# A change to a kernel

A Trainium2 kernel in Tile for eight cores. Each change is traced through the code before it is run; then its result is given, and at the end why.

## The inputs

From the reference program:

~~~python
kernel_name = 'mk_vit_tower_cls_d1_tok_img768_r4_ffe6b0'
~~~

The reference program's inputs, by name, type and shape, before any split over the cores:

~~~text
x: bfloat16 [8, 3, 128, 128]
cls_tok: bfloat16 [1, 1, 192]
L0_tok_W: bfloat16 [768, 192]
L0_tok_b: bfloat16 [192]
L0_tok_positions: bfloat16 [1, 192, 14, 14]
L0_tok_cls_embedding: bfloat16 [1, 1, 192]
L0_attn_Wqr: bfloat16 [192, 192]
L0_attn_Wqi: bfloat16 [192, 192]
L0_attn_Wkr: bfloat16 [192, 192]
L0_attn_Wki: bfloat16 [192, 192]
L0_attn_Wv: bfloat16 [192, 192]
L0_ffn_attn_q: bfloat16 [4, 192, 768]
L0_ffn_attn_k: bfloat16 [4, 192, 768]
L0_ffn_attn_v: bfloat16 [4, 192, 768]
L0_ffn_attn_o: bfloat16 [4, 768, 192]
L0_ffn_ffn_wi: bfloat16 [4, 192, 768]
L0_ffn_ffn_wo: bfloat16 [4, 768, 192]
L0_ffn_ln1: bfloat16 [4, 192]
L0_ffn_ln2: bfloat16 [4, 192]
L0_ffn_ln_f: bfloat16 [192]
L0_ffn_rel_emb: bfloat16 [32, 12]
L0_ffn_gate_w: bfloat16 [2, 192, 8]
L0_ffn_moe_w1: bfloat16 [2, 8, 192, 768]
L0_ffn_moe_w2: bfloat16 [2, 8, 768, 192]
~~~

## The kernel

This version passes the check below.

~~~python
import ml_dtypes
import numpy as np
import concourse.bass as bass
from concourse import mybir
BF = mybir.dt.bfloat16
F32 = mybir.dt.float32
AF = mybir.ActivationFunctionType
OP = mybir.AluOpType
AX = mybir.AxisListType
ET = mybir.EngineType
N = 66
D = 192
H = 12
L = 4
E = 8
FF = 768
NEG_BUCKETS = [0, 1, 2, 3, 4, 5, 6, 7, 8, 8, 8, 8, 9, 9, 9, 9, 10, 10, 10, 10, 10, 10, 10] + [11] * 9 + [12] * 14 + [13] * 18 + [14] * 2
POS_BUCKETS = [0] + [b + 16 for b in NEG_BUCKETS[1:]]
def input_shard_spec():
    return {"x": (("core_a", "core_b", "hbm"), None, None, None)}
def _consts():
    oh = np.zeros((32, 262), np.float32)
    for i in range(131):
        d = i - 65
        b = POS_BUCKETS[d] if d >= 0 else NEG_BUCKETS[-d]
        oh[b, i] = 1.0
        oh[b, 131 + 130 - i] = 1.0
    c = np.zeros((128, 268), np.float32)
    c[:, 0:128] = np.eye(128)
    for j in range(N):
        c[j, 128 + N - 1 - j] = 1.0
    c[0, 194] = 1.0
    c[1, 195] = 1.0
    c[2, 196 : 194 + N] = 1.0
    c[0:N, 260:268] = np.arange(8)
    return c.astype(ml_dtypes.bfloat16), oh.astype(ml_dtypes.bfloat16)
def kernel(tc, ins, outs):
    nc = tc.nc
    out = outs[0]
    cst_np, oh_np = _consts()
    cst_d = nc.inline_tensor(cst_np, name="cst")
    oh_d = nc.inline_tensor(oh_np, name="oh")
    idf_d = nc.inline_tensor(np.eye(96, dtype=np.float32), name="idf")
    scr = nc.dram_tensor("bias_scr", [12, 262], BF)
    with (
        tc.tile_pool(name="w", bufs=1) as wp,
        tc.tile_pool(name="lw", bufs=3) as lwp,
        tc.tile_pool(name="mw", bufs=8) as mwp,
        tc.tile_pool(name="sb", bufs=2) as sp,
        tc.tile_pool(name="ph", bufs=1, space=bass.MemoryType.PSUM) as php,
        tc.tile_pool(name="pw", bufs=1, space=bass.MemoryType.PSUM) as pwp,
        tc.tile_pool(name="pa", bufs=6, space=bass.MemoryType.PSUM) as pap,
    ):
        with tc.manual_schedule(engines={ET.PE, ET.Activation, ET.DVE, ET.Pool, ET.SP}):
            mine = _body(tc, nc, ins, scr, cst_d, oh_d, idf_d, wp, lwp, mwp, sp, php, pwp, pap)
        every = mwp.tile([33, 8, 2 * D], BF, name="every", tag="w1")
        with tc.collective(replica_groups=[list(range(8))], shared_outs=[every[:]], sems=1) as cc:
            (recv,) = cc.sems
            inc = cc.remote_dma_broadcast_einops(every[:], mine[:], remote_sem=recv, repeat="R p f -> S p R f")
            cc.wait_inc(recv, inc, acquire=[every[:]])
        nc.sync.dma_start(out=out[:, :, :].rearrange("r (p s) f -> p r (s f)", s=2), in_=every[:])
def _body(tc, nc, ins, scr, cst_d, oh_d, idf_d, wp, lwp, mwp, sp, php, pwp, pap):
    V, S, G, T = nc.vector, nc.scalar, nc.gpsimd, nc.tensor
    def ps(shape, dt=F32):
        return pap.tile(shape, dt, name="pa", tag="pa")
    def wt(shape, name, dt=BF):
        return wp.tile(shape, dt, name=name)
    def st(shape, name, dt=F32):
        return sp.tile(shape, dt, name=name, tag=name)
    def mm(o, lhsT, rhs, start=False, stop=True):
        T.matmul(o, lhsT, rhs, start=start, stop=stop, skip_group_check=True)
    x2 = wt([96, 1032], "x2")
    xin = ins["x"]
    def load_x(r, c, eng):
        eng.dma_start(
            out=x2[r * 48 + c * 16 : r * 48 + (c + 1) * 16, 8 - 8 * r : 1032 - 8 * r].rearrange("p (a w) -> p a w", a=8),
            in_=xin[0, c, :, :].rearrange("(a i) w -> i a w", i=16),
        )
    wtok = wt([96, 8, D], "wtok")
    wtv = ins["L0_tok_W"][:, :].rearrange("(p r j) d -> r p j d", j=8, r=2)
    cst = wt([128, 268], "cst_sb")
    posf = wt([96, 2, 14, 14], "posf")
    rows = wt([3, D], "rows")
    relb = wt([32, H], "relb")
    oh = wt([32, 262], "oh_sb")
    lnr = wt([9, D], "lnr")
    idf = wt([96, 96], "idf_sb", F32)
    for c in range(3):
        load_x(0, c, nc.sync)
    for c in range(3):
        load_x(1, c, nc.scalar)
    nc.sync.dma_start(out=wtok[0:48], in_=wtv[0])
    nc.scalar.dma_start(out=wtok[48:96], in_=wtv[1])
    nc.sync.dma_start(out=cst[:], in_=cst_d[:])
    nc.scalar.dma_start(out=posf[:], in_=ins["L0_tok_positions"][0].rearrange("(c p) a b -> p c a b", p=96))
    aw = {}
    for i, nm in enumerate(("Wqr", "Wqi", "Wkr", "Wki", "Wv")):
        aw[nm] = wt([96, 2, D], "aw" + nm)
        (nc.sync, nc.scalar)[i == 1].dma_start(out=aw[nm][:], in_=ins["L0_attn_" + nm][:, :].rearrange("(c p) d -> p c d", p=96))
    S.preload_act_table_set("natural_log_exp_and_others")
    G.dma_start(out=rows[0:1, :], in_=ins["cls_tok"][0, :, :])
    G.dma_start(out=rows[1:2, :], in_=ins["L0_tok_cls_embedding"][0, :, :])
    G.dma_start(out=rows[2:3, :], in_=ins["L0_tok_b"][:].unsqueeze(0))
    G.dma_start(out=relb[:], in_=ins["L0_ffn_rel_emb"][:, :])
    G.dma_start(out=oh[:], in_=oh_d[:])
    G.dma_start(out=lnr[0:4, :], in_=ins["L0_ffn_ln1"][:, :])
    G.dma_start(out=lnr[4:8, :], in_=ins["L0_ffn_ln2"][:, :])
    G.dma_start(out=lnr[8:9, :], in_=ins["L0_ffn_ln_f"][:].unsqueeze(0))
    G.dma_start(out=idf[:], in_=idf_d[:])
    gw = {}
    for m in range(2):
        gw[2 * m + 1] = wt([96, 2, E], f"gw{m}")
        G.dma_start(out=gw[2 * m + 1][:], in_=ins["L0_ffn_gate_w"][m].rearrange("(c p) e -> p c e", p=96))
    wq, wk, wv, wo, wi, wf = [], [], [], [], [], []
    w1, w2 = {}, {}
    for l in range(L):
        for lst, nm, key in ((wq, "wq", "attn_q"), (wk, "wk", "attn_k"), (wv, "wv", "attn_v")):
            t = lwp.tile([96, 2, FF], BF, name=f"{nm}{l}", tag=nm)
            nc.sync.dma_start(out=t[:], in_=ins["L0_ffn_" + key][l].rearrange("(c p) f -> p c f", p=96))
            lst.append(t)
        t = lwp.tile([128, 6, D], BF, name=f"wo{l}", tag="wo")
        nc.sync.dma_start(out=t[:], in_=ins["L0_ffn_attn_o"][l].rearrange("(t p) d -> p t d", p=128))
        wo.append(t)
        t = lwp.tile([96, 2, FF], BF, name=f"wi{l}", tag="wi")
        nc.sync.dma_start(out=t[:], in_=ins["L0_ffn_ffn_wi"][l].rearrange("(c p) f -> p c f", p=96))
        wi.append(t)
        t = lwp.tile([128, 3, 2 * D], BF, name=f"wf{l}", tag="wf")
        nc.sync.dma_start(out=t[:], in_=ins["L0_ffn_ffn_wo"][l].rearrange("(t p s) d -> p t (s d)", p=128, s=2))
        wf.append(t)
        if l in (1, 3):
            m = l // 2
            w1[l], w2[l] = [], []
            for e in range(0, E, 2):
                a = mwp.tile([96, 2, 2, FF], BF, name=f"w1_{m}_{e}", tag="w1")
                b = mwp.tile([128, 2, 3, 2 * D], BF, name=f"w2_{m}_{e}", tag="w2")
                nc.sync.dma_start(out=a[:], in_=ins["L0_ffn_moe_w1"][m, e : e + 2].rearrange("e (c p) f -> p e c f", p=96))
                nc.sync.dma_start(out=b[:], in_=ins["L0_ffn_moe_w2"][m, e : e + 2].rearrange("e (t p s) d -> p e t (s d)", p=128, s=2))
                w1[l] += [a[:, 0], a[:, 1]]
                w2[l] += [b[:, 0], b[:, 1]]
    ident = cst[:, 0:128]
    i66 = cst[0:N, 0:N]
    i96 = cst[0:96, 0:96]
    anti = cst[0:N, 128 : 128 + N]
    sel = cst[0:3, 194 : 194 + N]
    ones = wt([96, 128], "ones")
    V.memset(ones[:], 1.0)
    epst = {}
    for e_ in (1e-5, 1e-6, 1e-11):
        t = wt([128, 1], f"eps{len(epst)}", F32)
        V.memset(t[:], e_)
        epst[e_] = t
    kbd4 = wt([128, 3, 4, N], "kbd4")
    V.memset(kbd4[:], 0.0)
    vm = wt([N, 2, 672], "vm")
    V.memset(vm[:], 0.0)
    ob = wt([N, 672], "ob")
    G.memset(ob[:], 0.0)
    G.memset(ob[:].rearrange("p (i w) -> p i w", w=112)[:, :, 0:16], 1.0)
    kbd, vbd = [], []
    for i in range(2):
        kbd.append(wt([128, 6, 2, N], f"kbd{i}"))
        vbd.append(wt([N, 6, 2, 128], f"vbd{i}"))
    G.memset(kbd[0][:], 0.0)
    G.memset(vbd[0][:], 0.0)
    e01 = wt([N, 2, 128], "e01")
    G.memset(e01[:], 0.0)
    G.memset(e01[:, 0, 0:64], 1.0)
    G.memset(e01[:, 1, 64:128], 1.0)
    posc = wt([96, 2, 14, 8], "posc")
    posr = wt([96, 2, 8, 8], "posr")
    pcv = posc[:].rearrange("p c a (b g) -> p (c a) b g", g=4)
    pfv = posf[:].rearrange("p c a (b g) -> p (c a) b g", g=7)
    V.tensor_copy(out=pcv[:, :, :, 0:1], in_=pfv[:, :, :, 0:1])
    V.tensor_copy(out=pcv[:, :, :, 1:4], in_=pfv[:, :, :, 1:6:2])
    psrc = posc[:].rearrange("p c (b a) g -> p (c b) a g", a=7)
    pdst = posr[:].rearrange("p c (b a) g -> p (c b) a g", a=4)
    V.tensor_copy(out=pdst[:, :, 0:1, :], in_=psrc[:, :, 0:1, :])
    V.tensor_copy(out=pdst[:, :, 1:4, :], in_=psrc[:, :, 1:6:2, :])
    hT0 = php.tile([96, 2, N], F32, name="hT", tag="hT")
    for j in range(8):
        for c in range(2):
            mm(hT0[:, c, 2:N], wtok[:, j, c * 96 : (c + 1) * 96], x2[:, 8 + j : 8 + j + 1009 : 16], start=(j == 0 and c == 0))
    for c in range(2):
        mm(hT0[:, c, 2:N], i96, posr[:, c].rearrange("p a b -> p (a b)"))
    for c in range(2):
        mm(hT0[:, c, :], rows[:, c * 96 : (c + 1) * 96], sel)
    wQ1 = wt([96, 2, H, 32], "wQ1")
    wQ2 = wt([96, 2, H, 32], "wQ2")
    wK1 = wt([96, 2, H, 32], "wK1")
    wVT = wt([96, 2, D], "wVT")
    def transp(nm):
        tp = ps([96, 2, D], BF)
        for c in range(2):
            for o in range(2):
                T.transpose(tp[:, c, o * 96 : (o + 1) * 96], aw[nm][:, o, c * 96 : (c + 1) * 96], i96)
        return tp, tp[:].rearrange("p c (h d) -> p c h d", d=16)
    def chain(ssum, parts, eps, scale, nm, cols=N):
        lg = st([parts, cols], "lg" + nm)
        S.activation(lg[:], ssum, AF.Ln, bias=epst[eps][0:parts, :], scale=scale)
        rs = st([parts, cols], "rs" + nm)
        S.activation(rs[:], lg[:], AF.Exp, scale=-0.5)
        return rs
    def mean_sub(hb, raw, dt, nm):
        ms = ps([96, N])
        for c in range(2):
            mm(ms[:], ones[:, 0:96], hb[:, c, :], start=(c == 0))
        hc = st([96, 2, N], "hc" + nm, dt)
        V.scalar_tensor_tensor(hc[:], ms[:].unsqueeze(1).to_broadcast([96, 2, N]), -1.0 / D, raw[:], op0=OP.mult, op1=OP.add)
        return hc
    def sumsq(sq):
        ss = ps([128, N])
        for c in range(2):
            mm(ss[:], ones[:], sq[:, c, :], start=(c == 0))
        return ss
    raw0 = sp.tile([96, 2, N], F32, name="raw0", tag="raw0", bufs=1)
    S.copy(raw0[:], hT0[:])
    hb = st([96, 2, N], "hb", BF)
    V.tensor_copy(out=hb[:], in_=hT0[:])
    tp, tpv = transp("Wqr")
    V.tensor_copy(out=wQ1[:, :, :, 0:16], in_=tpv)
    S.mul(wQ2[:, :, :, 16:32], tpv, -1.0)
    hcb = mean_sub(hb, raw0, BF, "a")
    sq = st([96, 2, N], "sq", BF)
    S.activation(sq[:], hcb[:], AF.Square)
    tp, tpv = transp("Wqi")
    V.tensor_copy(out=wQ1[:, :, :, 16:32], in_=tpv)
    S.copy(wQ2[:, :, :, 0:16], tpv)
    ss = ps([128, N])
    for c in range(2):
        mm(ss[:], ones[:], sq[:, c, :], start=(c == 0))
    ssc = ps([N, 1])
    for c in range(2):
        mm(ssc[:], sq[:, c, :], ones[:, 0:1], start=(c == 0))
    tpk, tpkv = transp("Wkr")
    V.tensor_copy(out=wK1[:, :, :, 0:16], in_=tpkv)
    rs = chain(ss[:], 128, 1e-5, 1.0 / D, "")
    rsc = chain(ssc[:], N, 1e-5, 1.0 / D, "c", 1)
    tpk, tpkv = transp("Wki")
    V.tensor_copy(out=wK1[:, :, :, 16:32], in_=tpkv)
    def proj(w, t, c):
        return w[:, c].rearrange("p h d -> p (h d)")[:, t * 128 : (t + 1) * 128]
    k1p = ps([128, 3, N])
    for t in range(3):
        for c in range(2):
            mm(k1p[:, t, :], proj(wK1, t, c), hcb[:, c, :], start=(t == 0 and c == 0))
    for i in range(4):
        sl = slice(i * 32, (i + 1) * 32)
        V.tensor_tensor(kbd4[sl, :, i, :], k1p[sl, :, :], rs[sl, :].unsqueeze(1).to_broadcast([32, 3, N]), op=OP.mult)
    q12p = ps([128, 6, N])
    for i, w in enumerate((wQ1, wQ2)):
        for t in range(3):
            for c in range(2):
                mm(q12p[:, i * 3 + t, :], proj(w, t, c), hcb[:, c, :], start=(i == 0 and t == 0 and c == 0))
    q12 = wt([128, 6, N], "q12")
    S.copy(q12[:], q12p[:])
    tp, _ = transp("Wv")
    S.copy(wVT[:], tp[:])
    lnw_f = wt([96, 2, 9], "lnw_f", F32)
    biasR = wt([N, H, N], "biasR")
    biasT = wt([N, H, N], "biasT")
    srp, sip, zt, szt = [], [], [], []
    parts = (((0, 0, 4), (1, 0, 2)), ((1, 2, 4), (2, 0, 4)))
    for g in range(2):
        pr = []
        for o in (0, 3):
            p_ = ps([N, 6, N])
            col = 0
            for t, a, b in parts[g]:
                mm(p_[:, col : col + b - a, :], q12[:, o + t, :], kbd4[:, t, a:b, :], start=(col == 0))
                col += b - a
            pr.append(p_)
        s1 = st([N, 6, N], "s1")
        S.activation(s1[:], pr[0][:], AF.Square, scale=rsc[:])
        s2 = st([N, 6, N], "s2")
        S.activation(s2[:], pr[1][:], AF.Square, scale=rsc[:])
        z = s1
        V.scalar_tensor_tensor(z[:].rearrange("p a b -> p (a b)"), s1[:].rearrange("p a b -> p (a b)"), 1.6e-17, s2[:].rearrange("p a b -> p (a b)"), op0=OP.max, op1=OP.add)
        zt.append((s1, s2))
        if g == 0:
            v0p = ps([N, D])
            for c in range(2):
                mm(v0p[:], hcb[:, c, :], wVT[:, c, :], start=(c == 0))
            for c in range(2):
                V.tensor_scalar_mul(
                    vm[:, c, :].rearrange("p (i w) -> p i w", w=112)[:, :, 0:16],
                    v0p[:, c * 96 : (c + 1) * 96].rearrange("p (i d) -> p i d", d=16),
                    rsc[:],
                )
    sds = []
    for g in range(2):
        sc, lz = zt[g]
        S.activation(lz[:], sc[:], AF.Ln, scale=0.0625)
        S.activation(sc[:], lz[:], AF.Exp, scale=0.5)
        mx = st([N, 6], "mx")
        V.tensor_reduce(mx[:], sc[:], axis=AX.X, op=OP.max)
        sd = st([N, 6, N], "sd", BF)
        V.tensor_tensor(sd[:], sc[:], mx[:].unsqueeze(2).to_broadcast([N, 6, N]), op=OP.subtract)
        sds.append(sd)
    tb_ps = ps([12, 262])
    T.matmul(tb_ps[:], relb[:], oh[:], start=True, stop=True)
    tb = wt([12, 262], "tb")
    V.tensor_copy(out=tb[:], in_=tb_ps[:])
    G.dma_start(out=scr[:, :], in_=tb[:])
    scr_t = scr[:, :].tensor
    G.dma_start(out=biasR[:], in_=bass.AP(scr_t, 0, [[1, N], [262, H], [1, N]]))
    G.dma_start(out=biasT[:], in_=bass.AP(scr_t, 131, [[1, N], [262, H], [1, N]]))
    G.memset(kbd[1][:], 0.0)
    G.memset(vbd[1][:], 0.0)
    lnp = ps([96, 2, 10], BF)
    for c in range(2):
        T.transpose(lnp[:, c, 0:9], lnr[:, c * 96 : (c + 1) * 96], ident[0:9, 0:9])
    V.tensor_copy(out=lnw_f[:], in_=lnp[:, :, 0:9])
    iota8 = wt([N, 8], "iota8", F32)
    V.tensor_copy(out=iota8[:], in_=cst[0:N, 260:268])
    h1 = wt([96, 2, N], "h1", F32)
    hb = st([96, 2, N], "hb", BF)
    for g in range(2):
        tq = ps([N, 6, N], BF)
        for j in range(6):
            T.transpose(tq[:, j, :], sds[g][:, j, :], i66)
        pt = st([N, 6, N], "pt", BF)
        S.activation(pt[:], tq[:], AF.Exp)
        sm = ps([96, N])
        for j in range(6):
            mm(sm[:], ob[:, j * 96 : (j + 1) * 96], pt[:, j, :], start=(j == 0))
        cx = ps([96, N])
        for j in range(6):
            mm(cx[:], vm[:, g, j * 96 : (j + 1) * 96], pt[:, j, :], start=(j == 0))
        lg = st([96, N], "lg0")
        S.activation(lg[:], sm[:], AF.Ln)
        rc = st([96, N], "rc0")
        S.activation(rc[:], lg[:], AF.Exp, scale=-1.0)
        cn = st([96, N], "cn0")
        V.tensor_tensor(cn[:], cx[:], rc[:], op=OP.mult)
        V.tensor_tensor(h1[:, g, :], cn[:], raw0[:, g, :], op=OP.add)
        V.tensor_copy(out=hb[:, g, :], in_=h1[:, g, :])
    hc = mean_sub(hb, h1, F32, "b")
    hT = php.tile([96, 2, N], F32, name="hT", tag="hT")
    hres = wt([96, 2, N], "hres", F32)
    def lnb(col):
        return lnw_f[:, :, col : col + 1].to_broadcast([96, 2, N])
    def bc(rs, n, parts=128):
        return rs[0:parts, :].unsqueeze(1).to_broadcast([parts, n, N])
    def up(w, nx, t, pst, n_, start):
        for c in range(2):
            mm(pst[:, n_, :], w[:, c, t * 128 : (t + 1) * 128], nx[:, c, :], start=(start and c == 0))
    def upf(w, nx, t, pst, n_, start):
        o = (t // 2) * 256 + t % 2
        for c in range(2):
            mm(pst[:, n_, :], w[:, c, o : o + 255 : 2], nx[:, c, :], start=(start and c == 0))
    def down(w, act, t, n_):
        for c in range(2):
            mm(hT[:, c, :], w[:, t, c * 96 : (c + 1) * 96], act[:, n_, :])
    def downf(w, act, t, n_):
        for c in range(2):
            o = (t % 2) * D + c * 96
            mm(hT[:, c, :], w[:, t // 2, o : o + 96], act[:, n_, :])
    for l in range(L):
        src = hc if l == 0 else hT
        kb, vb = kbd[l % 2], vbd[l % 2]
        hw = st([96, 2, N], "hw", BF)
        V.tensor_tensor(hw[:], src[:], lnb(l), op=OP.mult)
        sq = st([96, 2, N], "sq", BF)
        S.activation(sq[:], src[:], AF.Square)
        ss = ps([128, N])
        qp = ps([128, 6, N])
        kp = ps([128, 6, N])
        for t in range(3):
            up(wq[l], hw, t, qp, t, t == 0)
        for c in range(2):
            mm(ss[:], ones[:], sq[:, c, :], start=(c == 0))
        if l == 0:
            rs = chain(ss[:], 128, 1e-11, (1.0 + 1e-6) / D, "")
            rln = chain(ss[0:96, :], 96, 1e-5, 1.0 / D, "n")
        else:
            rs = chain(ss[:], 128, 1e-6, 1.0 / D, "")
        nx = st([96, 2, N], "nx", BF)
        G.tensor_tensor(nx[:], hw[:], bc(rs, 2, 96), op=OP.mult)
        if l == 0:
            G.tensor_tensor(hres[:], hc[:], bc(rln, 2, 96), op=OP.mult)
        for t in range(3):
            up(wk[l], hw, t, kp, t, t == 0)
        for t in range(3, 6):
            up(wq[l], hw, t, qp, t, False)
        for t in range(3, 6):
            up(wk[l], hw, t, kp, t, False)
        q = st([128, 6, N], "q", BF)
        for g in range(2):
            gs = slice(3 * g, 3 * g + 3)
            V.tensor_tensor(q[:, gs, :], qp[:, gs, :], bc(rs, 3), op=OP.mult)
            for hh in range(2):
                hs = slice(hh * 64, (hh + 1) * 64)
                V.tensor_tensor(kb[hs, gs, hh, :], kp[hs, gs, :], rs[hs, :].unsqueeze(1).to_broadcast([64, 3, N]), op=OP.mult)
        vps = [ps([N, 3, 2, 64]) for _ in range(2)]
        sps = [ps([N, 6, N])]
        mm(sps[0][:], anti, biasR[:, 0:6, :], start=True)
        def vproj(f):
            for c in range(2):
                mm(vps[f][:], nx[:, c, :], wv[l][:, c, f * 384 : (f + 1) * 384], start=(c == 0))
            S.copy(vb[:, f * 3 : (f + 1) * 3, 0, 0:64], vps[f][:, :, 0, :])
            S.copy(vb[:, f * 3 : (f + 1) * 3, 1, 64:128], vps[f][:, :, 1, :])
        vproj(0)
        for j in range(3):
            mm(sps[0][:, 2 * j : 2 * j + 2, :], q[:, j, :], kb[:, j])
        sps.append(ps([N, 6, N]))
        mm(sps[1][:], anti, biasR[:, 6:12, :], start=True)
        for j in range(3):
            mm(sps[1][:, 2 * j : 2 * j + 2, :], q[:, 3 + j, :], kb[:, 3 + j])
        ngs = []
        for g in range(2):
            ng = st([N, 6], "ng", BF)
            V.tensor_reduce(ng[:], sps[g][:], axis=AX.X, op=OP.max, negate=True)
            ngs.append(ng)
        stp = []
        for g in range(2):
            s_ = ps([N, 6, N])
            mm(s_[:], anti, biasT[:, g * 6 : (g + 1) * 6, :], start=True)
            for j in range(6):
                h = g * 6 + j
                mm(s_[:, j, :], kb[:, h // 2, h % 2, :], q[:, h // 2, :])
            stp.append(s_)
            if g == 0:
                vproj(1)
                for j in range(6):
                    mm(s_[:, j, :], ngs[0][:, j : j + 1].to_broadcast([N, N]), i66)
        for j in range(6):
            mm(stp[1][:, j, :], ngs[1][:, j : j + 1].to_broadcast([N, N]), i66)
        if l == 0:
            T.matmul(hT[:], idf[:], hres[:], start=True, stop=True, skip_group_check=True)
        pts = []
        for g in range(2):
            pt = st([N, 6, N], "pt", BF)
            S.activation(pt[:], stp[g][:], AF.Exp)
            pts.append(pt)
        cxs, css = [], []
        for g in range(2):
            pt = pts[g]
            sm = ps([128, 3, N])
            ptv = pt[:].rearrange("p (t a) q -> p t a q", a=2)
            for a in range(2):
                mm(sm[:], e01[:, a, :], ptv[:, :, a, :], start=(a == 0))
            cx = ps([128, 3, N])
            for j in range(6):
                h = g * 6 + j
                mm(cx[:, j // 2, :], vb[:, h // 2, h % 2, :], pt[:, j, :], start=(j == 0))
            lg = st([128, 3, N], "lg2")
            S.activation(lg[:], sm[:], AF.Ln)
            rc = st([128, 3, N], "rc2")
            S.activation(rc[:], lg[:], AF.Exp, scale=-1.0)
            cs = st([128, 3, N], "cs", BF)
            V.tensor_tensor(cs[:], cx[:], rc[:], op=OP.mult)
            css.append(cs)
        for g in range(2):
            for j in range(3):
                down(wo[l], css[g], g * 3 + j, j)
        moe = l in (1, 3)
        sq = st([96, 2, N], "sq", BF)
        S.activation(sq[:], hT[:], AF.Square)
        ha = st([128, 6, N], "ha", BF)
        if not moe:
            hw = st([96, 2, N], "hw", BF)
            V.tensor_tensor(hw[:], hT[:], lnb(4 + l), op=OP.mult)
            ss = ps([128, N])
            hps = [ps([128, 3, N]) for _ in range(2)]
            for t in range(3):
                upf(wi[l], hw, t, hps[0], t, t == 0)
            for c in range(2):
                mm(ss[:], ones[:], sq[:, c, :], start=(c == 0))
            rs = chain(ss[:], 128, 1e-6, 1.0 / D, "")
            for t in range(3):
                upf(wi[l], hw, 3 + t, hps[1], t, t == 0)
            for g in range(2):
                V.scalar_tensor_tensor(ha[:, 3 * g : 3 * g + 3, :], hps[g][:], 0.0, bc(rs, 3), op0=OP.max, op1=OP.mult)
            for t in range(6):
                downf(wf[l], ha, t, t)
            continue
        ss = ps([128, N])
        for c in range(2):
            mm(ss[:], ones[:], sq[:, c, :], start=(c == 0))
        rs = chain(ss[:], 128, 1e-6, 1.0 / D, "")
        S.preload_act_table_set("gelu_and_others")
        nx = st([96, 2, N], "nx", BF)
        for c in range(2):
            V.scalar_tensor_tensor(nx[:, c, :], hT[:, c, :], lnw_f[:, c, 4 + l : 5 + l], rs[0:96, :], op0=OP.mult, op1=OP.mult)
        gp = ps([N, E])
        for c in range(2):
            mm(gp[:], nx[:, c, :], gw[l][:, c, :], start=(c == 0))
        t8 = st([N, 8], "t8")
        V.max(t8[:], gp[:])
        ix = st([N, 8], "ix", mybir.dt.uint32)
        V.max_index(ix[:], t8[:], gp[:])
        hps = [ps([128, 3, N]) for _ in range(2)]
        for g in range(2):
            for t in range(3):
                upf(wi[l], nx, 3 * g + t, hps[g], t, t == 0)
        dl = st([N, 1], "dl")
        V.tensor_tensor(dl[:], t8[:, 0:1], t8[:, 1:2], op=OP.subtract)
        ixf = st([N, 2], "ixf")
        G.tensor_copy(out=ixf[:], in_=ix[:, 0:2])
        th = st([N, 1], "th")
        S.activation(th[:], dl[:], AF.Tanh, scale=0.5)
        V.tensor_scalar_max(ha[:, 0:3, :], hps[0][:], 0.0)
        g2 = st([N, 2], "g2")
        V.tensor_scalar(g2[:, 0:1], th[:], 0.5, 0.5, op0=OP.mult, op1=OP.add)
        V.tensor_scalar(g2[:, 1:2], th[:], -0.5, 0.5, op0=OP.mult, op1=OP.add)
        ca = st([N, E], "ca")
        V.tensor_scalar(ca[:], iota8[:], ixf[:, 0:1], g2[:, 0:1], op0=OP.is_equal, op1=OP.mult)
        cb = st([N, E], "cb")
        V.tensor_scalar(cb[:], iota8[:], ixf[:, 1:2], g2[:, 1:2], op0=OP.is_equal, op1=OP.mult)
        cw = st([N, E], "cw", BF)
        V.tensor_tensor(cw[:], ca[:], cb[:], op=OP.add)
        V.tensor_scalar_max(ha[:, 3:6, :], hps[1][:], 0.0)
        cwb = sp.tile([128, E, N], BF, name="cwb", tag="cwb", bufs=1)
        hes, ges = {}, {}
        def w1e(e):
            hp = ps([128, 6, N])
            for t in range(6):
                upf(w1[l][e], nx, t, hp, t, t == 0)
            ge = sp.tile([128, 6, N], BF, name="ge", tag="ge", bufs=4)
            S.activation(ge[:], hp[:], AF.Gelu)
            ges[e] = ge
        def w2e(e):
            gg = sp.tile([128, 6, N], BF, name="gg", tag="gg", bufs=3)
            V.tensor_tensor(gg[:], ges[e][:], cwb[:, e, :].unsqueeze(1).to_broadcast([128, 6, N]), op=OP.mult)
            for t in range(6):
                downf(w2[l][e], gg, t, t)
        w1e(0)
        w1e(1)
        for t in range(6):
            downf(wf[l], ha, t, t)
        for f in range(2):
            cp = ps([128, 4, N])
            for e in range(4):
                mm(cp[:, e, :], cw[:, f * 4 + e : f * 4 + e + 1].to_broadcast([N, 128]), i66, start=(e == 0))
            V.tensor_copy(out=cwb[:, f * 4 : f * 4 + 4, :], in_=cp[:])
        w1e(2)
        for e in range(E):
            w2e(e)
            if e + 3 < E:
                w1e(e + 3)
            if e + 3 == E - 1:
                S.preload_act_table_set("natural_log_exp_and_others")
    sq = st([96, 2, N], "sq", BF)
    S.activation(sq[:], hT[:], AF.Square)
    ss = sumsq(sq)
    fo = sp.tile([96, 2, N], F32, name="fo", tag="fo", bufs=1)
    V.tensor_tensor(fo[:], hT[:], lnb(8), op=OP.mult)
    rs = chain(ss[:], 128, 1e-6, 1.0 / D, "")
    f2 = sp.tile([96, 2, N], F32, name="f2", tag="f2", bufs=1)
    V.tensor_tensor(f2[:], fo[:], bc(rs, 2, 96), op=OP.mult)
    fb = st([96, 2, N], "fb", BF)
    V.tensor_tensor(fb[:], f2[:], h1[:], op=OP.add)
    ot = ps([33, 2, D], BF)
    for s_ in range(2):
        for c in range(2):
            T.transpose(ot[:, s_, c * 96 : (c + 1) * 96], fb[:, c, s_ : N : 2], i96)
    mine = wt([33, 2 * D], "mine")
    V.tensor_copy(out=mine[:], in_=ot[:].rearrange("p a d -> p (a d)"))
    return mine
~~~

## The check

Each version is built for the chip and then run in the instruction-level simulator with its race detector on. The run must end, and the outputs must be finite and agree with the reference within bounds. A version can fail by a data race, a semaphore race, a deadlock, NaN or inf, wrong values, a read of memory that it has not written, or a refusal by the build. The simulator fills memory that was never written with NaN and refuses most reads of bytes that still belong to an earlier tile. Tile gives a tile its slot at its first write; tiles of one tag take their slots in the order in which the code first writes them, while other ready work may be reordered; a deadlock over slots is found when the kernel is built. The race detector takes semaphore waits and drains, with what follows from them, as order. Queue order serves between TensorE's matmuls and transposes, except in the row-tile case below; on another engine it does not order a compute instruction's write after an earlier compute instruction's read, whatever the distance. It also counts as data races, when nothing orders them, two engines on one PSUM bank and 32-partition quadrant, reads included; two matmuls from different row tiles of one tiling mode into one bank and quadrant; and two Pool instructions in which different Q7 cores both read or both write the same 16 partitions, the cores being counted from each operand's start partition. A wait on an engine's compute instruction covers its earlier compute instructions. Most reads of SBUF or PSUM bytes last written under another tensor's name are refused, padding included.

## Change 1, to the kernel above

~~~diff
--- before.py
+++ after.py
@@ -69,14 +69,15 @@
         return sp.tile(shape, dt, name=name, tag=name)
     def mm(o, lhsT, rhs, start=False, stop=True):
         T.matmul(o, lhsT, rhs, start=start, stop=stop, skip_group_check=True)
-    x2 = wt([96, 1032], "x2")
+    x2 = lwp.tile([96, 2, FF], BF, name="x2", tag="wv")[:].rearrange("p a b -> p (a b)")
     xin = ins["x"]
     def load_x(r, c, eng):
         eng.dma_start(
             out=x2[r * 48 + c * 16 : r * 48 + (c + 1) * 16, 8 - 8 * r : 1032 - 8 * r].rearrange("p (a w) -> p a w", a=8),
             in_=xin[0, c, :, :].rearrange("(a i) w -> i a w", i=16),
         )
-    wtok = wt([96, 8, D], "wtok")
+    wtok_t = wt([96, 8 * D + 32], "wtok")
+    wtok = wtok_t[:, 0 : 8 * D].rearrange("p (j d) -> p j d", d=D)
     wtv = ins["L0_tok_W"][:, :].rearrange("(p r j) d -> r p j d", j=8, r=2)
     cst = wt([128, 268], "cst_sb")
     posf = wt([96, 2, 14, 14], "posf")
@@ -85,24 +86,30 @@
     oh = wt([32, 262], "oh_sb")
     lnr = wt([9, D], "lnr")
     idf = wt([96, 96], "idf_sb", F32)
-    for c in range(3):
-        load_x(0, c, nc.sync)
-    for c in range(3):
-        load_x(1, c, nc.scalar)
+    aw = {nm: wt([96, 2, D], "aw" + nm) for nm in ("Wqr", "Wqi", "Wkr", "Wki", "Wv")}
+    def load_aw(nm, eng):
+        eng.dma_start(out=aw[nm][:], in_=ins["L0_attn_" + nm][:, :].rearrange("(c p) d -> p c d", p=96))
+    load_x(0, 0, nc.sync)
+    load_x(1, 0, nc.scalar)
+    load_x(0, 2, G)
+    load_x(0, 1, nc.sync)
+    load_x(1, 1, nc.scalar)
+    load_x(1, 2, G)
     nc.sync.dma_start(out=wtok[0:48], in_=wtv[0])
     nc.scalar.dma_start(out=wtok[48:96], in_=wtv[1])
     nc.sync.dma_start(out=cst[:], in_=cst_d[:])
     nc.scalar.dma_start(out=posf[:], in_=ins["L0_tok_positions"][0].rearrange("(c p) a b -> p c a b", p=96))
-    aw = {}
-    for i, nm in enumerate(("Wqr", "Wqi", "Wkr", "Wki", "Wv")):
-        aw[nm] = wt([96, 2, D], "aw" + nm)
-        (nc.sync, nc.scalar)[i == 1].dma_start(out=aw[nm][:], in_=ins["L0_attn_" + nm][:, :].rearrange("(c p) d -> p c d", p=96))
+    load_aw("Wkr", nc.sync)
+    load_aw("Wqr", nc.scalar)
+    load_aw("Wki", nc.sync)
+    load_aw("Wqi", nc.sync)
+    load_aw("Wv", nc.sync)
     S.preload_act_table_set("natural_log_exp_and_others")
+    G.dma_start(out=relb[:], in_=ins["L0_ffn_rel_emb"][:, :])
+    G.dma_start(out=oh[:], in_=oh_d[:])
     G.dma_start(out=rows[0:1, :], in_=ins["cls_tok"][0, :, :])
     G.dma_start(out=rows[1:2, :], in_=ins["L0_tok_cls_embedding"][0, :, :])
     G.dma_start(out=rows[2:3, :], in_=ins["L0_tok_b"][:].unsqueeze(0))
-    G.dma_start(out=relb[:], in_=ins["L0_ffn_rel_emb"][:, :])
-    G.dma_start(out=oh[:], in_=oh_d[:])
     G.dma_start(out=lnr[0:4, :], in_=ins["L0_ffn_ln1"][:, :])
     G.dma_start(out=lnr[4:8, :], in_=ins["L0_ffn_ln2"][:, :])
     G.dma_start(out=lnr[8:9, :], in_=ins["L0_ffn_ln_f"][:].unsqueeze(0))
@@ -113,37 +120,53 @@
         G.dma_start(out=gw[2 * m + 1][:], in_=ins["L0_ffn_gate_w"][m].rearrange("(c p) e -> p c e", p=96))
     wq, wk, wv, wo, wi, wf = [], [], [], [], [], []
     w1, w2 = {}, {}
-    for l in range(L):
+    biasR = wt([N, H, N], "biasR")
+    biasT = wt([N, H, N], "biasT")
+    tb = wt([12, 262], "tb")
+    def padded(pool, name, tag, n):
+        t = pool.tile([128, n + 32], BF, name=name, tag=tag)
+        G.memset(t[:, n : n + 32], 0.0)
+        return t
+    def load_layer(l):
         for lst, nm, key in ((wq, "wq", "attn_q"), (wk, "wk", "attn_k"), (wv, "wv", "attn_v")):
             t = lwp.tile([96, 2, FF], BF, name=f"{nm}{l}", tag=nm)
             nc.sync.dma_start(out=t[:], in_=ins["L0_ffn_" + key][l].rearrange("(c p) f -> p c f", p=96))
             lst.append(t)
-        t = lwp.tile([128, 6, D], BF, name=f"wo{l}", tag="wo")
-        nc.sync.dma_start(out=t[:], in_=ins["L0_ffn_attn_o"][l].rearrange("(t p) d -> p t d", p=128))
+        t = padded(lwp, f"wo{l}", "wo", 6 * D)
+        nc.sync.dma_start(out=t[:, 0 : 6 * D].rearrange("p (t d) -> p t d", d=D), in_=ins["L0_ffn_attn_o"][l].rearrange("(t p) d -> p t d", p=128))
         wo.append(t)
+        if l == 0:
+            scr_t = scr[:, :].tensor
+            nc.sync.dma_start(out=biasR[:], in_=bass.AP(scr_t, 0, [[1, N], [262, H], [1, N]]))
+            nc.sync.dma_start(out=biasT[:], in_=bass.AP(scr_t, 131, [[1, N], [262, H], [1, N]]))
         t = lwp.tile([96, 2, FF], BF, name=f"wi{l}", tag="wi")
         nc.sync.dma_start(out=t[:], in_=ins["L0_ffn_ffn_wi"][l].rearrange("(c p) f -> p c f", p=96))
         wi.append(t)
-        t = lwp.tile([128, 3, 2 * D], BF, name=f"wf{l}", tag="wf")
-        nc.sync.dma_start(out=t[:], in_=ins["L0_ffn_ffn_wo"][l].rearrange("(t p s) d -> p t (s d)", p=128, s=2))
+        t = padded(lwp, f"wf{l}", "wf", 6 * D)
+        nc.sync.dma_start(out=t[:, 0 : 6 * D].rearrange("p (t x) -> p t x", t=3), in_=ins["L0_ffn_ffn_wo"][l].rearrange("(t p s) d -> p t (s d)", p=128, s=2))
         wf.append(t)
-        if l in (1, 3):
-            m = l // 2
-            w1[l], w2[l] = [], []
-            for e in range(0, E, 2):
-                a = mwp.tile([96, 2, 2, FF], BF, name=f"w1_{m}_{e}", tag="w1")
-                b = mwp.tile([128, 2, 3, 2 * D], BF, name=f"w2_{m}_{e}", tag="w2")
-                nc.sync.dma_start(out=a[:], in_=ins["L0_ffn_moe_w1"][m, e : e + 2].rearrange("e (c p) f -> p e c f", p=96))
-                nc.sync.dma_start(out=b[:], in_=ins["L0_ffn_moe_w2"][m, e : e + 2].rearrange("e (t p s) d -> p e t (s d)", p=128, s=2))
-                w1[l] += [a[:, 0], a[:, 1]]
-                w2[l] += [b[:, 0], b[:, 1]]
+    def load_moe(l):
+        m = l // 2
+        w1[l], w2[l] = [], []
+        for e in range(0, E, 2):
+            a = mwp.tile([96, 2, 2, FF], BF, name=f"w1_{m}_{e}", tag="w1")
+            b = padded(mwp, f"w2_{m}_{e}", "w2", 12 * D)
+            nc.sync.dma_start(out=a[:], in_=ins["L0_ffn_moe_w1"][m, e : e + 2].rearrange("e (c p) f -> p e c f", p=96))
+            nc.sync.dma_start(out=b[:, 0 : 12 * D].rearrange("p (e t x) -> p e t x", e=2, t=3), in_=ins["L0_ffn_moe_w2"][m, e : e + 2].rearrange("e (t p s) d -> p e t (s d)", p=128, s=2))
+            w1[l] += [a[:, 0], a[:, 1]]
+            w2[l] += [b[:, 0 : 6 * D + 32], b[:, 6 * D : 12 * D + 32]]
     ident = cst[:, 0:128]
     i66 = cst[0:N, 0:N]
     i96 = cst[0:96, 0:96]
     anti = cst[0:N, 128 : 128 + N]
     sel = cst[0:3, 194 : 194 + N]
-    ones = wt([96, 128], "ones")
-    V.memset(ones[:], 1.0)
+    ones_t = wt([128, 512], "ones")
+    V.memset(ones_t[:], 1.0)
+    ones = ones_t[0:96, 0:128]
+    wrm = pwp.tile([128, 512], F32, name="wrm")
+    def warm(n):
+        for _ in range(n):
+            T.matmul(wrm[:], ones_t[:, 0:128], ones_t[:], start=True, stop=True)
     epst = {}
     for e_ in (1e-5, 1e-6, 1e-11):
         t = wt([128, 1], f"eps{len(epst)}", F32)
@@ -153,6 +176,7 @@
     V.memset(kbd4[:], 0.0)
     vm = wt([N, 2, 672], "vm")
     V.memset(vm[:], 0.0)
+    V.memset(wtok_t[:, 8 * D :], 0.0)
     ob = wt([N, 672], "ob")
     G.memset(ob[:], 0.0)
     G.memset(ob[:].rearrange("p (i w) -> p i w", w=112)[:, :, 0:16], 1.0)
@@ -160,8 +184,8 @@
     for i in range(2):
         kbd.append(wt([128, 6, 2, N], f"kbd{i}"))
         vbd.append(wt([N, 6, 2, 128], f"vbd{i}"))
-    G.memset(kbd[0][:], 0.0)
-    G.memset(vbd[0][:], 0.0)
+        G.memset(kbd[i][:], 0.0)
+        G.memset(vbd[i][:], 0.0)
     e01 = wt([N, 2, 128], "e01")
     G.memset(e01[:], 0.0)
     G.memset(e01[:, 0, 0:64], 1.0)
@@ -176,10 +200,12 @@
     pdst = posr[:].rearrange("p c (b a) g -> p (c b) a g", a=4)
     V.tensor_copy(out=pdst[:, :, 0:1, :], in_=psrc[:, :, 0:1, :])
     V.tensor_copy(out=pdst[:, :, 1:4, :], in_=psrc[:, :, 1:6:2, :])
-    hT0 = php.tile([96, 2, N], F32, name="hT", tag="hT")
+    hT0_t = php.tile([128, 2, N], F32, name="hT", tag="hT")
+    hT0 = hT0_t[0:96]
+    warm(7)
     for j in range(8):
         for c in range(2):
-            mm(hT0[:, c, 2:N], wtok[:, j, c * 96 : (c + 1) * 96], x2[:, 8 + j : 8 + j + 1009 : 16], start=(j == 0 and c == 0))
+            mm(hT0_t[:, c, 2:N], wtok_t[:, j * D + c * 96 : j * D + c * 96 + 128], x2[:, 8 + j : 8 + j + 1009 : 16], start=(j == 0 and c == 0))
     for c in range(2):
         mm(hT0[:, c, 2:N], i96, posr[:, c].rearrange("p a b -> p (a b)"))
     for c in range(2):
@@ -201,42 +227,50 @@
         S.activation(rs[:], lg[:], AF.Exp, scale=-0.5)
         return rs
     def mean_sub(hb, raw, dt, nm):
-        ms = ps([96, N])
-        for c in range(2):
-            mm(ms[:], ones[:, 0:96], hb[:, c, :], start=(c == 0))
+        ms = ps([128, N])
+        for c in range(2):
+            mm(ms[:], ones, hb[:, c, :], start=(c == 0))
         hc = st([96, 2, N], "hc" + nm, dt)
-        V.scalar_tensor_tensor(hc[:], ms[:].unsqueeze(1).to_broadcast([96, 2, N]), -1.0 / D, raw[:], op0=OP.mult, op1=OP.add)
+        V.scalar_tensor_tensor(hc[:], ms[0:96, :].unsqueeze(1).to_broadcast([96, 2, N]), -1.0 / D, raw[:], op0=OP.mult, op1=OP.add)
         return hc
     def sumsq(sq):
         ss = ps([128, N])
         for c in range(2):
-            mm(ss[:], ones[:], sq[:, c, :], start=(c == 0))
+            mm(ss[:], ones, sq[:, c, :], start=(c == 0))
         return ss
+    tb_ps = ps([12, 262])
+    T.matmul(tb_ps[:], relb[:], oh[:], start=True, stop=True)
     raw0 = sp.tile([96, 2, N], F32, name="raw0", tag="raw0", bufs=1)
-    S.copy(raw0[:], hT0[:])
     hb = st([96, 2, N], "hb", BF)
-    V.tensor_copy(out=hb[:], in_=hT0[:])
+    V.tensor_copy(out=hb[:], in_=hT0)
+    S.copy(raw0[:], hT0)
+    tp, tpv = transp("Wkr")
+    hcb = mean_sub(hb, raw0, BF, "a")
+    V.tensor_copy(out=wK1[:, :, :, 0:16], in_=tpv)
+    sq = st([96, 2, N], "sq", BF)
+    S.activation(sq[:], hcb[:], AF.Square)
+    tp, tpv = transp("Wki")
+    V.tensor_copy(out=wK1[:, :, :, 16:32], in_=tpv)
+    V.tensor_copy(out=tb[:], in_=tb_ps[:])
+    nc.sync.dma_start(out=scr[:, :], in_=tb[:])
+    load_layer(0)
+    load_layer(1)
+    load_moe(1)
+    load_layer(2)
+    ss = ps([128, N])
+    for c in range(2):
+        mm(ss[:], ones, sq[:, c, :], start=(c == 0))
+    ssc = ps([N, 1])
+    for c in range(2):
+        mm(ssc[:], sq[:, c, :], ones[:, 0:1], start=(c == 0))
     tp, tpv = transp("Wqr")
     V.tensor_copy(out=wQ1[:, :, :, 0:16], in_=tpv)
+    rs = chain(ss[:], 128, 1e-5, 1.0 / D, "")
     S.mul(wQ2[:, :, :, 16:32], tpv, -1.0)
-    hcb = mean_sub(hb, raw0, BF, "a")
-    sq = st([96, 2, N], "sq", BF)
-    S.activation(sq[:], hcb[:], AF.Square)
     tp, tpv = transp("Wqi")
     V.tensor_copy(out=wQ1[:, :, :, 16:32], in_=tpv)
     S.copy(wQ2[:, :, :, 0:16], tpv)
-    ss = ps([128, N])
-    for c in range(2):
-        mm(ss[:], ones[:], sq[:, c, :], start=(c == 0))
-    ssc = ps([N, 1])
-    for c in range(2):
-        mm(ssc[:], sq[:, c, :], ones[:, 0:1], start=(c == 0))
-    tpk, tpkv = transp("Wkr")
-    V.tensor_copy(out=wK1[:, :, :, 0:16], in_=tpkv)
-    rs = chain(ss[:], 128, 1e-5, 1.0 / D, "")
     rsc = chain(ssc[:], N, 1e-5, 1.0 / D, "c", 1)
-    tpk, tpkv = transp("Wki")
-    V.tensor_copy(out=wK1[:, :, :, 16:32], in_=tpkv)
     def proj(w, t, c):
         return w[:, c].rearrange("p h d -> p (h d)")[:, t * 128 : (t + 1) * 128]
     k1p = ps([128, 3, N])
@@ -256,8 +290,6 @@
     tp, _ = transp("Wv")
     S.copy(wVT[:], tp[:])
     lnw_f = wt([96, 2, 9], "lnw_f", F32)
-    biasR = wt([N, H, N], "biasR")
-    biasT = wt([N, H, N], "biasT")
     srp, sip, zt, szt = [], [], [], []
     parts = (((0, 0, 4), (1, 0, 2)), ((1, 2, 4), (2, 0, 4)))
     for g in range(2):
@@ -296,16 +328,6 @@
         sd = st([N, 6, N], "sd", BF)
         V.tensor_tensor(sd[:], sc[:], mx[:].unsqueeze(2).to_broadcast([N, 6, N]), op=OP.subtract)
         sds.append(sd)
-    tb_ps = ps([12, 262])
-    T.matmul(tb_ps[:], relb[:], oh[:], start=True, stop=True)
-    tb = wt([12, 262], "tb")
-    V.tensor_copy(out=tb[:], in_=tb_ps[:])
-    G.dma_start(out=scr[:, :], in_=tb[:])
-    scr_t = scr[:, :].tensor
-    G.dma_start(out=biasR[:], in_=bass.AP(scr_t, 0, [[1, N], [262, H], [1, N]]))
-    G.dma_start(out=biasT[:], in_=bass.AP(scr_t, 131, [[1, N], [262, H], [1, N]]))
-    G.memset(kbd[1][:], 0.0)
-    G.memset(vbd[1][:], 0.0)
     lnp = ps([96, 2, 10], BF)
     for c in range(2):
         T.transpose(lnp[:, c, 0:9], lnr[:, c * 96 : (c + 1) * 96], ident[0:9, 0:9])
@@ -314,28 +336,33 @@
     V.tensor_copy(out=iota8[:], in_=cst[0:N, 260:268])
     h1 = wt([96, 2, N], "h1", F32)
     hb = st([96, 2, N], "hb", BF)
+    tqs = []
     for g in range(2):
         tq = ps([N, 6, N], BF)
         for j in range(6):
             T.transpose(tq[:, j, :], sds[g][:, j, :], i66)
+        tqs.append(tq)
+    for g in range(2):
+        tq = tqs[g]
         pt = st([N, 6, N], "pt", BF)
         S.activation(pt[:], tq[:], AF.Exp)
-        sm = ps([96, N])
+        sm = ps([128, N])
         for j in range(6):
-            mm(sm[:], ob[:, j * 96 : (j + 1) * 96], pt[:, j, :], start=(j == 0))
-        cx = ps([96, N])
+            mm(sm[:], ob[:, j * 96 : j * 96 + 128], pt[:, j, :], start=(j == 0))
+        cx = ps([128, N])
         for j in range(6):
-            mm(cx[:], vm[:, g, j * 96 : (j + 1) * 96], pt[:, j, :], start=(j == 0))
+            mm(cx[:], vm[:, g, j * 96 : j * 96 + 128], pt[:, j, :], start=(j == 0))
         lg = st([96, N], "lg0")
-        S.activation(lg[:], sm[:], AF.Ln)
+        S.activation(lg[:], sm[0:96, :], AF.Ln)
         rc = st([96, N], "rc0")
         S.activation(rc[:], lg[:], AF.Exp, scale=-1.0)
         cn = st([96, N], "cn0")
-        V.tensor_tensor(cn[:], cx[:], rc[:], op=OP.mult)
+        V.tensor_tensor(cn[:], cx[0:96, :], rc[:], op=OP.mult)
+        V.tensor_tensor(hb[:, g, :], cn[:], raw0[:, g, :], op=OP.add)
         V.tensor_tensor(h1[:, g, :], cn[:], raw0[:, g, :], op=OP.add)
-        V.tensor_copy(out=hb[:, g, :], in_=h1[:, g, :])
     hc = mean_sub(hb, h1, F32, "b")
-    hT = php.tile([96, 2, N], F32, name="hT", tag="hT")
+    hT_t = php.tile([128, 2, N], F32, name="hT", tag="hT")
+    hT = hT_t[0:96]
     hres = wt([96, 2, N], "hres", F32)
     def lnb(col):
         return lnw_f[:, :, col : col + 1].to_broadcast([96, 2, N])
@@ -350,25 +377,29 @@
             mm(pst[:, n_, :], w[:, c, o : o + 255 : 2], nx[:, c, :], start=(start and c == 0))
     def down(w, act, t, n_):
         for c in range(2):
-            mm(hT[:, c, :], w[:, t, c * 96 : (c + 1) * 96], act[:, n_, :])
+            mm(hT_t[:, c, :], w[:, t * D + c * 96 : t * D + c * 96 + 128], act[:, n_, :])
     def downf(w, act, t, n_):
         for c in range(2):
-            o = (t % 2) * D + c * 96
-            mm(hT[:, c, :], w[:, t // 2, o : o + 96], act[:, n_, :])
+            o = t * D + c * 96
+            mm(hT_t[:, c, :], w[:, o : o + 128], act[:, n_, :])
     for l in range(L):
-        src = hc if l == 0 else hT
+        src = hc[:] if l == 0 else hT
         kb, vb = kbd[l % 2], vbd[l % 2]
+        sq = st([96, 2, N], "sq", BF)
+        S.activation(sq[:], src, AF.Square)
         hw = st([96, 2, N], "hw", BF)
-        V.tensor_tensor(hw[:], src[:], lnb(l), op=OP.mult)
-        sq = st([96, 2, N], "sq", BF)
-        S.activation(sq[:], src[:], AF.Square)
+        V.tensor_tensor(hw[:], src, lnb(l), op=OP.mult)
         ss = ps([128, N])
-        qp = ps([128, 6, N])
-        kp = ps([128, 6, N])
+        qk = [ps([128, 2, 3, N]) for _ in range(2)]
+        warm(2)
+        for c in range(2):
+            mm(ss[:], ones, sq[:, c, :], start=(c == 0))
         for t in range(3):
-            up(wq[l], hw, t, qp, t, t == 0)
-        for c in range(2):
-            mm(ss[:], ones[:], sq[:, c, :], start=(c == 0))
+            up(wq[l], hw, t, qk[0][:, 0], t, t == 0)
+        for t in range(3):
+            up(wk[l], hw, t, qk[0][:, 1], t, False)
+        for t in range(3):
+            up(wq[l], hw, 3 + t, qk[1][:, 0], t, t == 0)
         if l == 0:
             rs = chain(ss[:], 128, 1e-11, (1.0 + 1e-6) / D, "")
             rln = chain(ss[0:96, :], 96, 1e-5, 1.0 / D, "n")
@@ -378,30 +409,30 @@
         G.tensor_tensor(nx[:], hw[:], bc(rs, 2, 96), op=OP.mult)
         if l == 0:
             G.tensor_tensor(hres[:], hc[:], bc(rln, 2, 96), op=OP.mult)
-        for t in range(3):
-            up(wk[l], hw, t, kp, t, t == 0)
-        for t in range(3, 6):
-            up(wq[l], hw, t, qp, t, False)
-        for t in range(3, 6):
-            up(wk[l], hw, t, kp, t, False)
         q = st([128, 6, N], "q", BF)
-        for g in range(2):
-            gs = slice(3 * g, 3 * g + 3)
-            V.tensor_tensor(q[:, gs, :], qp[:, gs, :], bc(rs, 3), op=OP.mult)
-            for hh in range(2):
-                hs = slice(hh * 64, (hh + 1) * 64)
-                V.tensor_tensor(kb[hs, gs, hh, :], kp[hs, gs, :], rs[hs, :].unsqueeze(1).to_broadcast([64, 3, N]), op=OP.mult)
+        V.tensor_tensor(q[:, 0:3, :], qk[0][:, 0], bc(rs, 3), op=OP.mult)
+        for hh in range(2):
+            hs = slice(hh * 64, (hh + 1) * 64)
+            V.tensor_tensor(kb[hs, 0:3, hh, :], qk[0][hs, 1], rs[hs, :].unsqueeze(1).to_broadcast([64, 3, N]), op=OP.mult)
+        V.tensor_tensor(q[:, 3:6, :], qk[1][:, 0], bc(rs, 3), op=OP.mult)
+        kp1 = ps([128, 3, N])
         vps = [ps([N, 3, 2, 64]) for _ in range(2)]
         sps = [ps([N, 6, N])]
+        warm(1)
         mm(sps[0][:], anti, biasR[:, 0:6, :], start=True)
+        for t in range(3):
+            up(wk[l], nx, 3 + t, kp1, t, t == 0)
+        for hh in range(2):
+            hs = slice(hh * 64, (hh + 1) * 64)
+            S.copy(kb[hs, 3:6, hh, :], kp1[hs])
         def vproj(f):
             for c in range(2):
                 mm(vps[f][:], nx[:, c, :], wv[l][:, c, f * 384 : (f + 1) * 384], start=(c == 0))
             S.copy(vb[:, f * 3 : (f + 1) * 3, 0, 0:64], vps[f][:, :, 0, :])
             S.copy(vb[:, f * 3 : (f + 1) * 3, 1, 64:128], vps[f][:, :, 1, :])
-        vproj(0)
         for j in range(3):
             mm(sps[0][:, 2 * j : 2 * j + 2, :], q[:, j, :], kb[:, j])
+        vproj(0)
         sps.append(ps([N, 6, N]))
         mm(sps[1][:], anti, biasR[:, 6:12, :], start=True)
         for j in range(3):
@@ -420,13 +451,13 @@
                 mm(s_[:, j, :], kb[:, h // 2, h % 2, :], q[:, h // 2, :])
             stp.append(s_)
             if g == 0:
-                vproj(1)
                 for j in range(6):
                     mm(s_[:, j, :], ngs[0][:, j : j + 1].to_broadcast([N, N]), i66)
+        vproj(1)
         for j in range(6):
             mm(stp[1][:, j, :], ngs[1][:, j : j + 1].to_broadcast([N, N]), i66)
         if l == 0:
-            T.matmul(hT[:], idf[:], hres[:], start=True, stop=True, skip_group_check=True)
+            T.matmul(hT, idf[:], hres[:], start=True, stop=True, skip_group_check=True)
         pts = []
         for g in range(2):
             pt = st([N, 6, N], "pt", BF)
@@ -455,28 +486,33 @@
                 down(wo[l], css[g], g * 3 + j, j)
         moe = l in (1, 3)
         sq = st([96, 2, N], "sq", BF)
-        S.activation(sq[:], hT[:], AF.Square)
+        S.activation(sq[:], hT, AF.Square)
         ha = st([128, 6, N], "ha", BF)
         if not moe:
             hw = st([96, 2, N], "hw", BF)
-            V.tensor_tensor(hw[:], hT[:], lnb(4 + l), op=OP.mult)
+            V.tensor_tensor(hw[:], hT, lnb(4 + l), op=OP.mult)
             ss = ps([128, N])
             hps = [ps([128, 3, N]) for _ in range(2)]
+            warm(2)
+            for c in range(2):
+                mm(ss[:], ones, sq[:, c, :], start=(c == 0))
             for t in range(3):
                 upf(wi[l], hw, t, hps[0], t, t == 0)
-            for c in range(2):
-                mm(ss[:], ones[:], sq[:, c, :], start=(c == 0))
             rs = chain(ss[:], 128, 1e-6, 1.0 / D, "")
             for t in range(3):
                 upf(wi[l], hw, 3 + t, hps[1], t, t == 0)
             for g in range(2):
                 V.scalar_tensor_tensor(ha[:, 3 * g : 3 * g + 3, :], hps[g][:], 0.0, bc(rs, 3), op0=OP.max, op1=OP.mult)
+            warm(2)
             for t in range(6):
                 downf(wf[l], ha, t, t)
+            if l == 0:
+                load_layer(3)
+                load_moe(3)
             continue
         ss = ps([128, N])
         for c in range(2):
-            mm(ss[:], ones[:], sq[:, c, :], start=(c == 0))
+            mm(ss[:], ones, sq[:, c, :], start=(c == 0))
         rs = chain(ss[:], 128, 1e-6, 1.0 / D, "")
         S.preload_act_table_set("gelu_and_others")
         nx = st([96, 2, N], "nx", BF)
@@ -541,10 +577,10 @@
             if e + 3 == E - 1:
                 S.preload_act_table_set("natural_log_exp_and_others")
     sq = st([96, 2, N], "sq", BF)
-    S.activation(sq[:], hT[:], AF.Square)
+    S.activation(sq[:], hT, AF.Square)
     ss = sumsq(sq)
     fo = sp.tile([96, 2, N], F32, name="fo", tag="fo", bufs=1)
-    V.tensor_tensor(fo[:], hT[:], lnb(8), op=OP.mult)
+    V.tensor_tensor(fo[:], hT, lnb(8), op=OP.mult)
     rs = chain(ss[:], 128, 1e-6, 1.0 / D, "")
     f2 = sp.tile([96, 2, N], F32, name="f2", tag="f2", bufs=1)
     V.tensor_tensor(f2[:], fo[:], bc(rs, 2, 96), op=OP.mult)
~~~

### Trace

**Step 1. The hunks in order.**
- `x2` becomes a `wv`-tag tile; `wtok_t` gets 32 more columns.
- Input DMAs are reordered, two onto Pool.
- `padded` adds 32 zeroed columns to `wo`, `wf`, `w2`. Loads become `load_layer` and `load_moe`. `biasR`, `biasT`, `tb` are named earlier, and their DMAs move to `nc.sync`.
- `ones_t` is [128,512]; `wrm` is a PSUM tile in `pwp`; `warm` writes it.
- Both `kbd` and `vbd` pairs are zeroed early.
- `hT0_t` and `hT_t` have 128 partitions, with 96-partition views.
- `ms`, `sm`, `cx` of the first attention become 128 rows.
- The weight transposes and `tb_ps` move. `tqs` holds two tiles.
- In the layers, Q and K share banks `qk[0]`; the second K half goes to `kp1` from `nx`; `vproj` moves.
- `load_layer(3)` and `load_moe(3)` follow layer 0.

**Step 2. x2 bounds and written bytes.** The tile has 1536 columns. Rows 0–47 are written at 8:1032, rows 48–95 at 0:1024. The reads are `8 + j : 8 + j + 1009 : 16`: j=0 gives 8..1016, j=3 gives 11..1019, j=7 gives 15..1023. All lie in both ranges, and all six row groups of 16 are loaded.

**Step 3. Does the `wv` tag deadlock?** Three slots take x2, wv0, wv1. wv2 needs x2's slot, freed by the patch matmuls, which depend on DMAs queued before it. wv3 is issued after layer 0's code, and wv0's last reader `vproj(1)` of layer 0 needs nothing later on SP. wq3, wk3, wo3, wi3, wf3 likewise follow the readers of their layer 0 tiles. The Pool memset of wf3 waits for `downf(wf[0], ...)`, whose inputs precede it on every queue. `w1` and `w2` use 4+4 of 8 slots, and `every` is the ninth `w1` tile, after the body. No cycle.

**Step 4. Padded weight reads.** For `wtok_t`, j=7, c=1 reads 1440:1568, and the tile ends at 1568. `V.memset(wtok_t[:, 8 * D :], 0.0)` precedes. For `down`/`downf`, t=0 reads 0:128, t=3, c=0 reads 576:704, t=5, c=1 reads 1056:1184, which is 6·192+32. The second expert slice runs to 12·D+32, the memset end; the first's extra 32 columns are expert data. `ob` and `vm` end at 608 of 672, all zeroed first. In the `ob` window for j the neighbouring block starts at 112+16j, beyond row 95, so the 96 useful rows keep their sums.

**Step 5. Space.** PSUM is 1+1+6 = 8 banks; `wrm` is 2048 bytes, exactly one. SBUF grows by 64·3·2 + 64·8 + 64 + 768 = 1728 bytes and loses x2's 2064, so the total does not grow.

**Step 6. Early `pa` slots.** First writes: tb_ps, Wkr, ms, Wki, ss, ssc, then Wqr. The `tb` copy stands in V's order before anything that needs Wqr. Wqi, k1p, q12p, Wv and pr[0] follow in slots freed by then; `rsc` is queued on S before `q12`. Then pr[1] and v0p take freed slots too. The second pair, lnp, tq0 and tq1, sm/cx and the second ms take freed slots in the same way. Each has its reader queued earlier.

**Step 7. Layer slots.** Order of first writes: ss, qk0, qk1, sps0, kp1, vps0, sps1, stp0, stp1, vps1, sm. sps1 needs the chain to read ss; stp0 and stp1 need V's q and kb products; vps1 and sm take slots freed by readers such as the `S.copy` of kp1 and the reduce of sps0, which need neither tile. `pts` exponentials follow the vproj copies on S, and those need only PE. No deadlock.

**Step 8. Arithmetic of Q and K.** qk[0] holds 396 fp32 = 1584 bytes. Its start on t=0, c=0 clears the bank's bits, so the K half's first writes overwrite. The second half of K uses `nx`, already `hw` times rs, so the plain copy equals the old product. `hb` is the same sum rounded to bf16.

**Step 9. Scratch in DRAM.** `scr` is written on SP after `tb`, then read by biasR and biasT on SP. The Trainium skill says one queue does not order these; a completion wait is needed. Tile tracks the tensor behind `scr[:, :].tensor` and makes the waits. The offsets 0 and 131 reach 65+11·262+65 and 131 more = 3143, the last element of 12·262.

**Step 10. Does anything touch hT rows 96–127 wrongly?** The patch matmuls write 128 rows of `hT0_t`, setting bits in the fourth quadrant for columns 2:66 of each half. Later `T.matmul(hT, idf[:], hres[:], start=True...)` names only 96 rows. The Trainium skill's PSUM page confines that clear to written quadrants, so the fourth keeps old bits and data. The first `down` into `hT_t[:, c, :]` with start False therefore adds onto `hT0_t` values there. Those are finite: weights, x2 and pads are all written. No line reads rows 96–127; every consumer takes `hT = hT_t[0:96]`. Useful rows are cleared and seeded correctly. What remains is whether the simulator counts the adding matmul as a read of bytes of the earlier tile; the printed lines do not settle this.

**Step 11. AP forms and operands.** `ones`, `hT`, `hT0` are APs, and the remaining uses `hT[:, c, :]`, `ones[:, 0:1]` slice them legally. `kp1[hs]` and `kb[hs, 3:6, hh, :]` are both [64,3,66]. Pool touches SBUF only. `warm` moves 512 columns into one bank, PE alone, after the memset. PE's `ms` and `sm` extra rows are started across all four quadrants.

**Step 12. Added neighbours.** The `hT0` reads by V and then S share a bank; Tile's bank tracking serialises them. The V and S writes to `kb` hit disjoint columns, and PE waits on both. The moved Pool memsets of `kbd[1]`, `vbd[1]` precede layer 1's writes.

**Step 13. Weighing.** Slots, bounds, values and queues close. The riskiest new access is the accumulation in the fourth quadrant of `hT_t`. Its values are closed off by `hT = hT_t[0:96]`, while a refusal as a foreign read would be G. The forecast leans to a pass with that as the main doubt.

Verdict before the run: it passes the check (chance of passing: 69 in 100).

### Result

The version read memory that it had not written, or went out of bounds.

~~~text
concourse.bass_interp.WorkerFailure: Worker process crashed during simulation: 1 (exit code 1), 2 (exit code 1), 3 (exit code 1), 4 (exit code 1), 5 (exit code 1), 6 (exit code 1), 7 (exit code 1), 8 (exit code 1)
Worker 1 raised RuntimeError: Attempt to read data for psum tensor hT_496 (id: 27) accessed memory that's potentially conflicting with
- hT_198 (line 203, id: 2)
(The other workers' errors are in this exception's `raised`, and on stderr.)
~~~

## Trying a fix

Step 10 found this: `hT_496` is `hT_t`, `hT_198` is `hT0_t` (line 203, id 2). The first `down` adds into rows 96–127 past the 96-row seed. A repair can start all 128 rows; widening `idf` with 32 zero columns does, keeping the wide accumulations.

~~~diff
--- before.py
+++ after.py
@@ -41,5 +41,5 @@
     cst_d = nc.inline_tensor(cst_np, name="cst")
     oh_d = nc.inline_tensor(oh_np, name="oh")
-    idf_d = nc.inline_tensor(np.eye(96, dtype=np.float32), name="idf")
+    idf_d = nc.inline_tensor(np.eye(96, 128, dtype=np.float32), name="idf")
     scr = nc.dram_tensor("bias_scr", [12, 262], BF)
     with (
@@ -86,5 +86,5 @@
     oh = wt([32, 262], "oh_sb")
     lnr = wt([9, D], "lnr")
-    idf = wt([96, 96], "idf_sb", F32)
+    idf = wt([96, 128], "idf_sb", F32)
     aw = {nm: wt([96, 2, D], "aw" + nm) for nm in ("Wqr", "Wqi", "Wkr", "Wki", "Wv")}
     def load_aw(nm, eng):
@@ -458,5 +458,5 @@
             mm(stp[1][:, j, :], ngs[1][:, j : j + 1].to_broadcast([N, N]), i66)
         if l == 0:
-            T.matmul(hT, idf[:], hres[:], start=True, stop=True, skip_group_check=True)
+            T.matmul(hT_t[:], idf[:], hres[:], start=True, stop=True, skip_group_check=True)
         pts = []
         for g in range(2):
~~~

The seed now clears and writes all four quadrants over both 66-column halves, with zeros in rows 96–127, so every later `down` and `downf` adds onto bytes of `hT_t`. Useful rows keep their sums. `idf` grows by 128 bytes per partition, less than the 336 that step 5 shows saved. The output stays at 132 columns in one bank. The main doubt is a second fault in the layers that the crash hid, such as a race or a slot misuse. Chance of passing: 85 in 100.

The patched version passed the check.

The passing run confirms that a seed over all 128 rows removes the refusal and that no second fault was hidden behind it; it was not run on a chip. The patch cures the fault: zeros replace the stale sums in rows 96–127. It adds no order and keeps the wide accumulations, at the cost of 32 zero columns in `idf`. Starting all 128 rows is not the only repair: accumulations 96 columns wide, as before the change, would stay inside the old seed. The widened `ms`, `sm` and `cx` already start at full width and need no mending.

## Why change 1 failed

The deciding rule is in the stated check: most reads of bytes last written under another tensor's name are refused. An accumulate onto set written-bits is such a read, even in rows that no consumer takes. A chip would only add stale values there, and every consumer reads `hT_t[0:96]`. Before the change, both tiles and every write to them had 96 rows, so the seed covered all that was later added to.

The trace in hindsight. Step 10 found the exact mechanism but closed it as undecided: "What remains is whether the simulator counts the adding matmul as a read of bytes of the earlier tile; the printed lines do not settle this." An add needs the old value, and the stated check refuses most reads of bytes last written under another tensor's name, so step 10's own facts gave this refusal before the run, on every schedule.

Step 13 leaned to a pass with the values "closed off by `hT = hT_t[0:96]`". That is true of the values, but the slice concerns the consumers, not the accumulate's own read, so it does not bear on the refusal. The counts in steps 2, 4, 5 and 9 hold when recounted, and the patched version showed no second fault.

To carry over. When a change widens accumulating matmuls to more PSUM rows in a reused slot, check that the `start=True` write of the new tile covers the same rows. An accumulate onto set bits counts as a read of the old tile, even in rows that nobody uses.
